# A change to a kernel

A Trainium2 kernel in Tile for eight cores. Each change is traced through the code before it is run; then its result is given, and at the end why.

## The inputs

From the reference program:

~~~python
kernel_name = 'mk_recurrent_d1_jaxref_r8_e9e358'
_drawn_inputs = setup_float32
def setup_float32(seed: int=0):
    np.random.seed(seed)
    _w = jnp.asarray
    def _L0_attn_setup():
        import jax, jax.numpy as jnp
        import numpy as np
        D_MODEL = 128
        NUM_HEADS = 16
        HEAD_DIM = D_MODEL // NUM_HEADS
        WINDOW = 128
        SCALE = HEAD_DIM ** (-0.5)
        key = jax.random.key(0)
        ks = jax.random.split(key, 5)
        B, S = (2, 256)
        x = jax.random.normal(ks[0], (B, S, D_MODEL), dtype=jnp.float32)
        init = lambda k: jax.random.normal(k, (D_MODEL, D_MODEL), dtype=jnp.float32) * D_MODEL ** (-0.5)
        return {'x': x, 'Wq': init(ks[1]), 'Wk': init(ks[2]), 'Wv': init(ks[3]), 'Wo': init(ks[4])}
    _L0_attn_in = _L0_attn_setup()
    def _L0_ffn_setup():
        import jax, jax.numpy as jnp
        import numpy as np
        E, D, F = (8, 128, 512)
        B, S = (4, 256)
        def _layernorm(x, g, b, eps=1e-05):
            mu = jnp.mean(x, axis=-1, keepdims=True)
            var = jnp.var(x, axis=-1, keepdims=True)
            return (x - mu) * jax.lax.rsqrt(var + eps) * g + b
        key = jax.random.key(0)
        ks = jax.random.split(key, 5)
        return {'input_features': jax.random.normal(ks[0], (B, S, D), jnp.float32), 'centroids': jax.random.normal(ks[1], (E, D), jnp.float32) * 0.1, 'ln_g': jnp.ones((E, D), jnp.float32), 'ln_b': jnp.zeros((E, D), jnp.float32), 'w1': jax.random.normal(ks[2], (E, F, D), jnp.float32) * (1.0 / np.sqrt(D).astype(np.float32)), 'b1': jnp.zeros((E, F), jnp.float32), 'w2': jax.random.normal(ks[3], (E, D, F), jnp.float32) * (1.0 / np.sqrt(F).astype(np.float32)), 'b2': jnp.zeros((E, D), jnp.float32)}
    _L0_ffn_in = _L0_ffn_setup()
    _d = {'L0_attn_x': _L0_attn_in['x'], 'L0_attn_Wq': _L0_attn_in['Wq'], 'L0_attn_Wk': _L0_attn_in['Wk'], 'L0_attn_Wv': _L0_attn_in['Wv'], 'L0_attn_Wo': _L0_attn_in['Wo'], 'L0_ffn_centroids': _L0_ffn_in['centroids'], 'L0_ffn_ln_g': _L0_ffn_in['ln_g'], 'L0_ffn_ln_b': _L0_ffn_in['ln_b'], 'L0_ffn_w1': _L0_ffn_in['w1'], 'L0_ffn_b1': _L0_ffn_in['b1'], 'L0_ffn_w2': _L0_ffn_in['w2'], 'L0_ffn_b2': _L0_ffn_in['b2']}
    _x0 = _d['L0_attn_x']
    _d['L0_attn_x'] = jax.random.normal(jax.random.fold_in(jax.random.key(0), 1), (4, 512, 128), dtype=_x0.dtype)
    del _x0
    return _d
def setup_float32(seed=0):
    import zlib
    import numpy as np
    out = dict(_drawn_inputs(seed))
    spreads = {'L0_ffn_ln_g': (1.0, 0.6),
     'L0_ffn_ln_b': (0.0, 0.8),
     'L0_ffn_b1': (0.0, 0.8),
     'L0_ffn_b2': (0.0, 0.8)}
    factors = {}
    for name, (base, spread) in spreads.items():
        noise = np.random.default_rng([zlib.crc32(name.encode()), seed]).standard_normal(out[name].shape)
        drawn = base * np.exp(spread * noise) if base else spread * noise
        out[name] = jnp.asarray(drawn.astype(out[name].dtype))
    for name, factor in factors.items():
        out[name] = (out[name] * factor).astype(out[name].dtype)
    return out
def setup_inputs():
    return {k: jnp.asarray(v).astype(jnp.bfloat16) for k, v in setup_float32(0).items()}
~~~

## The kernel

This version passes the check below.

~~~python
import numpy as np
import ml_dtypes
import concourse.bass as bass
from concourse import mybir
from concourse.libnrt import PhysicalAddress, logical_to_physical_core_id
from concourse.replica_groups import get_dma_mask_from_physical
from concourse.kernels.custom_comms.mesh import tile_mesh_allgather_device
BF = mybir.dt.bfloat16
F32 = mybir.dt.float32
U32 = mybir.dt.uint32
I32 = mybir.dt.int32
ALU = mybir.AluOpType
ACTF = mybir.ActivationFunctionType
AX = mybir.AxisListType
EPS = 1e-5
SCALE = 8.0 ** -0.5
BIG = 1e30
CAP = 64
SAFE = 64.0
GROUPS = [list(range(8))]
def input_shard_spec():
    all8 = ("core_a", "core_b", "hbm")
    return {
        "L0_attn_x": (("core_a", "core_b"), None, None),
        "L0_ffn_ln_g": (all8, None),
        "L0_ffn_ln_b": (all8, None),
        "L0_ffn_w1": (all8, None, None),
        "L0_ffn_b1": (all8, None),
        "L0_ffn_w2": (all8, None, None),
    }
def kernel(tc, ins, outs):
    nc = tc.nc
    x = ins["L0_attn_x"]
    out = outs[0]
    eye = np.eye(128, dtype=np.float32)
    k_np = np.zeros((128, 476), np.float32)
    k_np[:, 0:128] = eye
    k_np[:, 128:256] = eye[::-1]
    for p in range(128):
        k_np[p, 256 + (p // 8) % 4] = 1.0
    k_np[:, 260:268] = np.arange(8)
    k_np[:, 268:284] = np.tile(256 * np.arange(8), 2)
    k_np[:, 332:460] = np.triu(np.ones((128, 128)))
    for p in range(128):
        k_np[p, 460 + p // 8] = 1.0
    s_row = (256 * np.arange(8)[:, None] + np.arange(1, CAP + 1)[None, :]).reshape(1, 512)
    s_np = np.zeros((128, 644), np.float32)
    s_np[:, 0:512] = s_row
    s_np[:, 512:516] = s_row.reshape(4, 128).T
    s_np[:, 516:644] = eye
    c_s = nc.inline_tensor(s_np.astype(np.float16), name="c_slots")
    c_k = nc.inline_tensor(k_np.astype(ml_dtypes.bfloat16), name="c_const")
    nc.scalar.preload_act_table_set("natural_log_exp_and_others")
    with (
        tc.tile_pool(name="sb", bufs=1) as sb,
        tc.tile_pool(name="wp", bufs=10) as wkp,
        tc.tile_pool(name="wh", bufs=4) as wkh,
        tc.psum_pool(name="ps", bufs=1) as ps,
    ):
        def pair(tag, shape, dt, name):
            return ps.tile(shape, dt, name=name, tag=tag)
        def bank(tag, shape, dt, name):
            return ps.tile(shape, dt, name=name, tag=tag)
        x4 = sb.tile([128, 4, 128], BF, name="x4")
        nc.sync.dma_start(out=x4[:], in_=x[0].rearrange("(k p) d -> p k d", p=128))
        cid = sb.tile([128, 476], BF, name="cid")
        nc.scalar.dma_start(out=cid[:], in_=c_k[:, :])
        ident = cid[:, 0:128]
        base = cid[:, 268:284]
        tri = cid[:, 332:460]
        heads = cid[:, 460:476]
        wnat = sb.tile([128, 4, 128], BF, name="wnat")
        nc.sync.dma_start(out=wnat[:, 1, :], in_=ins["L0_attn_Wk"][:, :])
        nc.scalar.dma_start(out=wnat[:, 0, :], in_=ins["L0_attn_Wq"][:, :])
        w1n = sb.tile([128, 4, 128], BF, name="w1n")
        nc.sync.dma_start(out=w1n[:].rearrange("p c d -> p (c d)"), in_=ins["L0_ffn_w1"][0].rearrange("(p c) d -> p (c d)", c=4))
        w2n = sb.tile([128, 512], BF, name="w2n")
        nc.scalar.dma_start(out=w2n[:], in_=ins["L0_ffn_w2"][0])
        nc.sync.dma_start(out=wnat[:, 2, :], in_=ins["L0_attn_Wv"][:, :])
        nc.sync.dma_start(out=wnat[:, 3, :], in_=ins["L0_attn_Wo"][:, :])
        F16 = mybir.dt.float16
        kc = sb.tile([128, 644], F16, name="kc")
        nc.sync.dma_start(out=kc[:], in_=c_s[:, :])
        keys = kc[:, 0:512]
        gb = sb.tile([128, 2], BF, name="gb")
        nc.gpsimd.dma_start(out=gb[:, 0:1], in_=ins["L0_ffn_ln_g"][0].rearrange("(p o) -> p o", o=1))
        nc.gpsimd.dma_start(out=gb[:, 1:2], in_=ins["L0_ffn_ln_b"][0].rearrange("(p o) -> p o", o=1))
        b1r = sb.tile([128, 512], BF, name="b1r")
        nc.vector.memset(b1r[:], 0.0)
        nc.gpsimd.dma_start(out=b1r[0:1, :], in_=ins["L0_ffn_b1"][:, :])
        cent = sb.tile([128, 128], BF, name="cent")
        nc.vector.memset(cent[:], 0.0)
        nc.gpsimd.dma_start(out=cent[0:8, :], in_=ins["L0_ffn_centroids"][:, :])
        b2n = sb.tile([128, 128], BF, name="b2n")
        nc.vector.memset(b2n[:], 0.0)
        nc.gpsimd.dma_start(out=b2n[0:8, :], in_=ins["L0_ffn_b2"][:, :])
        E = mybir.EngineType
        order = tc.manual_schedule(engines={E.PE, E.Activation, E.DVE, E.Pool})
        order.__enter__()
        zeros = sb.tile([128, 512], BF, name="zeros")
        nc.vector.memset(zeros[:], 0.0)
        warm = bank("y", [128, 512], F32, "warm")
        for i in range(7):
            nc.tensor.matmul(warm[:], lhsT=zeros[:, 0:128], rhs=zeros[:], start=True, stop=True, skip_group_check=True)
        vh = nc.vector.partition_id() % 2
        sh = nc.sync.partition_id() % 2
        xe = sb.tile([128, 256], BF, name="xe")
        nc.sync.dma_start(out=xe[0:64, :], in_=x[0][bass.ds(sh * 384, 128), :].rearrange("(p t) d -> p (t d)", t=2))
        nc.sync.dma_start(out=xe[64:128, :], in_=x[0][bass.ds(sh * 128 + 128, 128), :].rearrange("(p t) d -> p (t d)", t=2))
        ones = sb.tile([128, 128], BF, name="ones")
        nc.vector.memset(ones[:], 1.0)
        on128 = sb.tile([128, 128], BF, name="on128")
        nc.vector.memset(on128[:], 1.0 / 128.0)
        vaug = sb.tile([128, 3, 16, 9], BF, name="vaug")
        nc.vector.memset(vaug[:, :, :, 8:9], 1.0)
        every = sb.tile([128, 7, 256], BF, name="every")
        nc.vector.memset(every[:], 0.0)
        xa = x4[:, bass.ds(vh * 3, 1), :].rearrange("p o d -> p (o d)")
        xb_ = x4[:, bass.ds(vh + 1, 1), :].rearrange("p o d -> p (o d)")
        xc = x4[:, bass.ds(2 - vh, 1), :].rearrange("p o d -> p (o d)")
        xs = [xa, xb_, xc]
        st = sb.tile([128, 3, 6], F32, name="st")
        mv = sb.tile([128, 3, 2], F32, name="mv")
        vv = sb.tile([128, 5], F32, name="vv")
        rr = sb.tile([128, 5], F32, name="rr")
        half = sb.tile([128, 3], F32, name="half")
        nc.vector.memset(half[:, 0:1], -0.5)
        nc.vector.memset(half[:, 1:3], 0.5)
        z = sb.tile([128, 3, 128], BF, name="z")
        zr = sb.tile([128, 384], BF, name="zr")
        zw = pair("c", [128, 1024], F32, "zw")
        zps = zw[:, 0:512].bitcast(BF)
        wf = zw[:, 512:1024]
        wt = sb.tile([128, 3, 128], BF, name="wt")
        aps = pair("b", [128, 2048], BF, "aps")
        cf = sb.tile([128, 12], F32, name="cf")
        ij = sb.tile([128, 128], BF, name="ij")
        kT = sb.tile([128, 384], BF, name="kT")
        qb = sb.tile([128, 256], BF, name="qb")
        qm = sb.tile([128, 4, 256], BF, name="qm")
        w1t = sb.tile([128, 512], BF, name="w1t")
        wsend1 = sb.tile([128, 512], BF, name="wsend1")
        wsend2 = sb.tile([128, 512], BF, name="wsend2")
        def normal(b, r):
            nc.vector.tensor_scalar(out=z[:, b, :], in0=xs[b], scalar1=mv[:, b, 0:1], scalar2=rr[:, r:r + 1], op0=ALU.subtract, op1=ALU.mult)
        gbf = sb.tile([128, 2], F32, name="gbf")
        nc.gpsimd.tensor_copy(gbf[:], gb[:])
        gn = sb.tile([128, 1], F32, name="gn")
        nc.gpsimd.tensor_scalar(out=gn[:], in0=gbf[:, 1:2], scalar1=gbf[:, 0:1], scalar2=1.0 / 128.0, op0=ALU.subtract, op1=ALU.mult)
        mone = sb.tile([128, 256], BF, name="mone")
        nc.gpsimd.affine_select(out=mone[:, 128:256], in_=ones[:], pattern=[[1, 128]], base=0, channel_multiplier=-1, compare_op=ALU.is_ge, fill=0.0)
        nc.gpsimd.affine_select(out=mone[:, 0:128], in_=ones[:], pattern=[[-1, 128]], base=0, channel_multiplier=1, compare_op=ALU.is_ge, fill=0.0)
        wgt = sb.tile([128, 2, 128], BF, name="wgt")
        nc.gpsimd.memset(wgt[:], 0.0)
        fold = sb.tile([128, 128], BF, name="fold")
        nc.gpsimd.tensor_scalar(out=fold[:], in0=ident, scalar1=gbf[:, 0:1], scalar2=gn[:], op0=ALU.mult, op1=ALU.add)
        for i in range(2):
            nc.tensor.transpose(aps[:, i * 128:(i + 1) * 128], wnat[:, i, :], ident)
        wps = pair("a", [128, 2048], BF, "wps")
        for c in range(4):
            nc.tensor.transpose(wps[:, c * 128:(c + 1) * 128], w1n[:, c, :], ident)
        for b in range(2):
            nc.vector.bn_stats(st[:, b, :], xs[b])
        for b in range(2):
            nc.vector.bn_aggr(mv[:, b, :], st[:, b, :])
        nc.vector.tensor_scalar_add(vv[:, 0:2], mv[:, 0:2, 1], EPS)
        nc.vector.tensor_scalar(out=vv[:, 2:4], in0=mv[:, 0:2, 1], scalar1=1.0 + EPS, scalar2=EPS + EPS * EPS, op0=ALU.mult, op1=ALU.add)
        nc.scalar.activation(rr[:, 0:4], vv[:, 0:4], ACTF.Ln)
        nc.scalar.activation(rr[:, 0:4], rr[:, 0:4], ACTF.Exp, scale=-0.5)
        nc.scalar.preload_act_table_set("exp_and_others")
        nc.vector.tensor_copy(ij[:], cid[:, bass.ds(vh * 128, 128)])
        nc.vector.tensor_copy(cf[:], cid[:, 256:268])
        normal(0, 0)
        normal(1, 1)
        for b in range(2):
            nc.tensor.transpose(zps[:, b * 128:(b + 1) * 128], z[:, b, :], ij[:])
        nc.vector.tensor_copy(wt[:, 0:2, :].rearrange("p a b -> p (a b)"), aps[:, 0:256])
        nc.vector.bn_stats(st[:, 2, :], xs[2])
        for b in range(2):
            nc.tensor.transpose(aps[:, 512 + b * 128:640 + b * 128], z[:, b, :], ident)
        nc.tensor.transpose(aps[:, 768:896], cent[:], ident)
        nc.tensor.transpose(aps[:, 256:384], wnat[:, 2, :], ident)
        w2v = w2n[:].rearrange("d (p c) -> d c p", c=4)
        nc.vector.tensor_copy(zr[:, 0:256], zps[:, 0:256])
        nc.vector.bn_aggr(mv[:, 2, :], st[:, 2, :])
        zn = sb.tile([128, 256], BF, name="zn")
        nc.vector.tensor_copy(zn[:], aps[:, 512:768])
        nc.vector.tensor_scalar_add(vv[:, 4:5], mv[:, 2, 1:2], EPS)
        nc.gpsimd.tensor_tensor(out=rr[:, 4:5], in0=vv[:, 4:5], in1=half[:, 0:1], op=ALU.pow)
        rat = sb.tile([128, 2], F32, name="rat")
        centT = sb.tile([128, 8], BF, name="centT")
        nc.vector.tensor_copy(centT[:], aps[:, 768:776])
        qps = bank("o", [128, 512], F32, "qps")
        kps = bank("y", [128, 512], F32, "kps")
        nc.tensor.matmul(qps[:, 0:256], lhsT=wt[:, 0, :], rhs=zr[:, 0:256], start=True, stop=True)
        nc.tensor.matmul(kps[:, 0:256], lhsT=wt[:, 1, :], rhs=zr[:, 0:256], start=True, stop=True)
        nc.scalar.copy(w1t[:], wps[:, 0:512])
        nc.vector.tensor_scalar(out=qm[:, 0, :], in0=qps[:, 0:256], scalar1=cf[:, 0:1], scalar2=None, op0=ALU.mult)
        nc.scalar.copy(kT[:, 0:256], kps[:, 0:256])
        nc.tensor.matmul(wf, lhsT=fold[:], rhs=w1t[:], start=True, stop=False)
        nc.tensor.matmul(wf.rearrange("d (c p) -> d c p", c=4), lhsT=on128[:], rhs=b1r[:].rearrange("o (p c) -> o c p", c=4), start=False, stop=True)
        nc.scalar.copy(wsend1[:], wf)
        normal(2, 4)
        nc.vector.tensor_copy(qb[:], qps[:, 0:256])
        wot = sb.tile([128, 128], BF, name="wot")
        sqk = sb.tile([128, 384], BF, name="sqk")
        sqq = sb.tile([128, 256], BF, name="sqq")
        def qmask(m):
            nc.vector.tensor_scalar(out=qm[:, m, :], in0=qb[:], scalar1=cf[:, m:m + 1], scalar2=None, op0=ALU.mult)
        def squares_k():
            nc.vector.tensor_tensor(out=sqk[:], in0=kT[:], in1=kT[:], op=ALU.mult)
        wall1 = sb.tile([128, 8, 512], BF, name="wall1")
        wall2 = sb.tile([128, 8, 512], BF, name="wall2")
        coll = tc.collective(replica_groups=GROUPS, shared_outs=[wall1[:], wall2[:]], sems=2)
        cw = coll.__enter__()
        def send1():
            return cw.remote_dma_broadcast_einops(wall1[:], wsend1[:], remote_sem=cw.sems[0], repeat="R p f -> S p R f")
        def send2(i1):
            i2 = cw.remote_dma_broadcast_einops(wall2[:], wsend2[:], remote_sem=cw.sems[1], repeat="R p f -> S p R f")
            cw.wait_inc(cw.sems[0], i1, acquire=[wall1[:]])
            cw.wait_inc(cw.sems[1], i2, acquire=[wall2[:]])
            coll.__exit__(None, None, None)
        opened = []
        def pv(P, gi, c0, kb, qb, h):
            nc.tensor.matmul(ops[:, qb * 144 + h * 9:qb * 144 + h * 9 + 9], lhsT=P[:, gi, c0:c0 + 128], rhs=vaug[:, kb, h, :],
                             start=not opened, stop=False, skip_group_check=True)
            opened.append(1)
        def keep_ge(ap, sign, n):
            nc.gpsimd.affine_select(out=ap, in_=ap, pattern=[[0, n], [-sign, 128]], base=0, channel_multiplier=sign,
                                    compare_op=ALU.is_ge, fill=0.0)
        def less_max(S, gi, c0, qb, h, nm):
            nc.tensor.matmul(S[:, gi, c0:c0 + 128], lhsT=nm[:, qb, h:h + 1].to_broadcast([128, 128]), rhs=ident, start=False, stop=True, skip_group_check=True)
        class Unit:
            def __init__(self, kind, gp, m=None):
                self.kind, self.gp, self.m = kind, gp, m
                self.heads = (lambda gi, mm: 4 * (2 * gp + gi) + mm)
            def mm(self, tag, nm=None):
                S = self.S = pair(tag, [128, 2, 512], F32, "S")
                gp, m = self.gp, self.m
                kw = dict(stop=(nm is None), skip_group_check=True)
                if self.kind == "ab":
                    for kb in range(2):
                        for gi in range(2):
                            r = slice(32 * (2 * gp + gi), 32 * (2 * gp + gi) + 32)
                            nc.tensor.matmul(S[:, gi, kb * 256:kb * 256 + 256], lhsT=kT[r, kb * 128:kb * 128 + 128], rhs=qm[r, m, :], start=True, **kw)
                            for qb_ in range(2 if nm is not None else 0):
                                less_max(S, gi, kb * 256 + qb_ * 128, qb_, self.heads(gi, m), nm)
                else:
                    for m in range(4):
                        for gi in range(2):
                            r = slice(32 * (2 * gp + gi), 32 * (2 * gp + gi) + 32)
                            nc.tensor.matmul(S[:, gi, m * 128:m * 128 + 128], lhsT=kT[r, 256:384], rhs=qm[r, m, 128:256], start=True, **kw)
                            if nm is not None:
                                less_max(S, gi, m * 128, 1, self.heads(gi, m), nm)
            def exp(self):
                self.P = wkp.tile([128, 2, 512], BF, name="P")
                nc.scalar.activation(self.P[:], self.S[:], ACTF.Exp, scale=SCALE)
            def mask(self, dve=False):
                P = self.P
                if dve:
                    nc.vector.tensor_tensor(out=P[:, :, 128:384], in0=P[:, :, 128:384], in1=mone[:].unsqueeze(1).to_broadcast([128, 2, 256]), op=ALU.mult)
                    return
                if self.kind == "ab":
                    keep_ge(P[:, :, 128:256], 1, 2)
                    keep_ge(P[:, :, 256:384], -1, 2)
                else:
                    keep_ge(P[:].rearrange("p g (m q) -> p (g m) q", m=4), -1, 8)
            def pv(self):
                P = self.P
                for gi in range(2):
                    if self.kind == "ab":
                        h = self.heads(gi, self.m)
                        pv(P, gi, 0, 0, 0, h)
                        pv(P, gi, 384, 1, 1, h)
                        pv(P, gi, 128, 0, 1, h)
                        pv(P, gi, 256, 1, 0, h)
                    else:
                        for m in range(4):
                            pv(P, gi, m * 128, 2, 1, self.heads(gi, m))
            def all(self, tag, nm):
                self.mm(tag, nm)
                self.exp()
                self.mask()
                self.pv()
        bad = sb.tile([128, 4], F32, name="bad")
        bmax = sb.tile([1, 2], F32, name="bmax")
        badb = sb.tile([128, 2], BF, name="badb")
        flag = sb.tile([1, 1], I32, name="flag")
        def squares_q():
            nc.vector.tensor_tensor(out=sqq[:], in0=qb[:], in1=qb[:], op=ALU.mult)
        def bound_mm(aff):
            for i, src in enumerate([sqk[:, 0:128], sqk[:, 128:256], sqk[:, 256:384], sqq[:, 0:128], sqq[:, 128:256]]):
                nc.tensor.matmul(aff[:, 16 * i:16 + 16 * i], lhsT=src, rhs=heads, start=True, stop=True, skip_group_check=True)
        def bound(aff):
            nc.vector.tensor_reduce(out=bad[:, 0:1], in_=aff[:, 0:48], op=ALU.max, axis=AX.X)
            nc.vector.tensor_reduce(out=bad[:, 1:2], in_=aff[:, 48:80], op=ALU.max, axis=AX.X)
        def overflow():
            nc.vector.scalar_tensor_tensor(out=pos[:], in0=mif[:], scalar=-256.0, in1=key[:], op0=ALU.mult, op1=ALU.add)
            nc.vector.tensor_reduce(out=bad[:, 2:3], in_=pos[:], op=ALU.max, axis=AX.X)
            nc.vector.tensor_scalar(out=bad[:, 3:4], in0=bad[:, 2:3], scalar1=CAP + 0.5, scalar2=1e15, op0=ALU.is_gt, op1=ALU.mult)
            nc.vector.tensor_scalar(out=badb[:], in0=bad[:, 0:2], scalar1=bad[:, 3:4], scalar2=None, op0=ALU.add)
        def late_mm():
            lps = pair("a", [128, 1024], F32, "lps")
            bound_mm(lps)
            for b in range(2):
                nc.tensor.matmul(lps[:, 256 + b * 128:384 + b * 128], lhsT=wgt[:, b, :], rhs=ident, start=True, stop=True, skip_group_check=True)
                nc.tensor.matmul(lps[:, 512 + b * 128:640 + b * 128], lhsT=keyh[:, b:b + 1].to_broadcast([128, 128]), rhs=kc[:, 516:644], start=True, stop=True, skip_group_check=True)
            return lps
        def late2_mm():
            for b in range(2):
                nc.tensor.matmul(sps[:, 512 + b * 128:640 + b * 128], lhsT=badb[:, b:b + 1].to_broadcast([128, 128]), rhs=ident, start=True, stop=True, skip_group_check=True)
        def vproj():
            vps = bank("o", [128, 512], F32, "vps")
            for b in range(3):
                nc.tensor.matmul(vps[:, b * 128:(b + 1) * 128], lhsT=zr[:, b * 128:(b + 1) * 128], rhs=wt[:, 2, :], start=True, stop=True)
            nc.tensor.matmul(vps[:, 384:512], lhsT=wt[:, 1, :], rhs=zr[:, 256:384], start=True, stop=True)
            return vps
        def vcopy(vps):
            nc.scalar.copy(vaug[:, :, :, 0:8], vps[:, 0:384].rearrange("p (b h c) -> p b h c", b=3, h=16))
        mx = sb.tile([128, 2, 8], F32, name="mx")
        mi = sb.tile([128, 2, 8], U32, name="mi")
        al = sb.tile([128, 2], F32, name="al")
        mif = sb.tile([128, 2], F32, name="mif")
        oneh = sb.tile([128, 2, 8], BF, name="oneh")
        wgT = sb.tile([128, 256], BF, name="wgT")
        ra = sb.tile([128, 2], F32, name="ra")
        u1 = sb.tile([128, 2, 128], BF, name="u1")
        posm = sb.tile([128, 2, 8], F32, name="posm")
        key = sb.tile([128, 2], F32, name="key")
        pos = sb.tile([128, 2], F32, name="pos")
        sel = sb.tile([128, 2, 8, 64], BF, name="sel")
        selT = sb.tile([128, 4, 256], BF, name="selT")
        keyh = sb.tile([128, 2], F16, name="keyh")
        krow = sb.tile([128, 256], F16, name="krow")
        kcol = sb.tile([128, 4], F32, name="kcol")
        nc.gpsimd.tensor_copy(kcol[:], kc[:, 512:516])
        usl = sb.tile([128, 512], BF, name="usl")
        iota8 = cf[:, 4:12].unsqueeze(1).to_broadcast([128, 2, 8])
        def aff_mm():
            aff = bank("y", [128, 512], F32, "aff")
            for b in range(2):
                nc.tensor.matmul(aff[:, b * 8:(b + 1) * 8], lhsT=zn[:, b * 128:(b + 1) * 128], rhs=centT[:], start=True, stop=True)
            return aff
        def route1(aff):
            nc.tensor.matmul(aff[:, 16:32], lhsT=ident, rhs=base, start=True, stop=False, skip_group_check=True)
            nc.tensor.matmul(aff[:, 16:24], lhsT=tri, rhs=oneh[:, 0, :], start=False, stop=True, skip_group_check=True)
            nc.tensor.matmul(aff[:, 24:32], lhsT=ones[:], rhs=oneh[:, 0, :], start=False, stop=False, skip_group_check=True)
            nc.tensor.matmul(aff[:, 24:32], lhsT=tri, rhs=oneh[:, 1, :], start=False, stop=True, skip_group_check=True)
        def route2(aff):
            nc.vector.tensor_tensor(out=posm[:], in0=aff[:, 16:32].rearrange("p (b e) -> p b e", b=2), in1=oneh[:], op=ALU.mult)
            nc.vector.tensor_reduce(out=key[:], in_=posm[:], op=ALU.max, axis=AX.X)
        def route4():
            for b in range(2):
                nc.vector.tensor_scalar(out=sel[:, b].rearrange("p e s -> p (e s)"), in0=keys, scalar1=key[:, b:b + 1], scalar2=None, op0=ALU.is_equal)
        def slots_mm():
            for b in range(2):
                nc.tensor.matmul(ups[:], lhsT=u1[:, b, :], rhs=sel[:, b].rearrange("p e s -> p (e s)"), start=(b == 0), stop=(b == 1))
        def slots(ups):
            nc.vector.tensor_copy(usl[:], ups[:])
        def selt(*slices):
            for q in slices:
                nc.vector.tensor_scalar(out=selT[:, q], in0=krow[:], scalar1=kcol[:, q:q + 1], scalar2=None, op0=ALU.is_equal)
        def expert1(hp, c):
                for e in range(8):
                    nc.tensor.matmul(hp[:, e * 64:(e + 1) * 64], lhsT=wall1[:, e, c * 128:(c + 1) * 128], rhs=usl[:, e * 64:(e + 1) * 64], start=True, stop=True)
        def relu(hp):
            hT = wkh.tile([128, 512], BF, name="hT")
            nc.vector.tensor_scalar_max(hT[:], hp[:, 0:512], 0.0)
            return hT
        def expert2(hT, c):
                for e in range(8):
                    o = 64 * (e % 2)
                    nc.tensor.matmul(yacc[o:o + 64, e // 2, :], lhsT=hT[:, e * 64:(e + 1) * 64], rhs=wall2[:, e, c * 128:(c + 1) * 128],
                                     start=(c == 0 and e < 2), stop=False, skip_group_check=True)
        rl = sb.tile([128, 2, 16], F32, name="rl")
        on = sb.tile([128, 2, 16, 8], BF, name="on")
        oT = sb.tile([128, 256], BF, name="oT")
        ysl = sb.tile([128, 4, 128], BF, name="ysl")
        th = sb.tile([128, 256], F32, name="th")
        w = sb.tile([128, 256], F32, name="w")
        gt = sb.tile([128, 256], BF, name="gt")
        res = sb.tile([128, 256], BF, name="res")
        def normalize():
            nc.vector.reciprocal(rl[:], ov[:, :, :, 8])
            nc.vector.tensor_tensor(out=on[:], in0=ov[:, :, :, 0:8], in1=rl[:].unsqueeze(3).to_broadcast([128, 2, 16, 8]), op=ALU.mult)
        def mix():
            otps = pair("b", [128, 2048], BF, "otps")
            for b in range(2):
                nc.tensor.transpose(otps[:, b * 128:(b + 1) * 128], on[:, b].rearrange("p h c -> p (h c)"), ij[:])
            nc.vector.tensor_copy(oT[:], otps[:, 0:256])
        def spin(n):
            for i in range(n):
                nc.tensor.matmul(ops[:, 384:512], lhsT=zeros[:, 0:128], rhs=zeros[:, 0:128], start=False, stop=False, skip_group_check=True)
        def zero(t):
            nc.tensor.matmul(t, lhsT=zeros[:, 0:128], rhs=zeros[:], start=True, stop=True, skip_group_check=True)
        def y_mm():
            for t in range(2):
                y = yps[:, t * 128:(t + 1) * 128]
                nc.tensor.matmul(y, lhsT=zn[:, t:256:2], rhs=ident, start=(t == 0), stop=False, skip_group_check=True)
                nc.tensor.matmul(y, lhsT=wgT[:, t:256:2], rhs=b2n[:], start=False, stop=False, skip_group_check=True)
        def y_late():
            for t in range(2):
                y = yps[:, t * 128:(t + 1) * 128]
                for q in range(4):
                    nc.tensor.matmul(y, lhsT=selT[:, q, t:256:2], rhs=ysl[:, q, :], start=False, stop=(q == 3), skip_group_check=True)
        def gate():
            nc.scalar.activation(th[:], yps[:, 0:256], ACTF.Tanh, scale=0.5)
            nc.vector.scalar_tensor_tensor(out=w[:], in0=th[:], scalar=1.0, in1=yps[:, 0:256], op0=ALU.add, op1=ALU.mult)
        def project():
            for t in range(2):
                nc.tensor.matmul(sps[:, t * 128:(t + 1) * 128], lhsT=oT[:, t:256:2], rhs=wot[:], start=True, stop=True)
        def combine():
            nc.vector.scalar_tensor_tensor(out=gt[:], in0=sps[:, 0:256], scalar=0.5, in1=w[:], op0=ALU.mult, op1=ALU.mult)
            nc.vector.tensor_tensor(out=res[:], in0=gt[:], in1=xe[:], op=ALU.add)
        U = [Unit("ab", 0, 0), Unit("ab", 1, 0), Unit("ab", 0, 1), Unit("ab", 1, 1), Unit("ab", 0, 2), Unit("ab", 0, 3),
             Unit("c", 0), Unit("c", 1), Unit("ab", 1, 2), Unit("ab", 1, 3)]
        i1 = send1()
        nc.gpsimd.tensor_tensor(out=rat[:], in0=vv[:, 0:2], in1=half[:, 1:3], op=ALU.pow)
        nc.gpsimd.tensor_tensor(out=rat[:], in0=rat[:], in1=rr[:, 2:4], op=ALU.mult)
        U[0].mm("a")
        U[0].exp()
        aff = aff_mm()
        nc.tensor.transpose(aps[:, 896:1024], z[:, 2, :], ij[:])
        for c in range(4):
            nc.tensor.transpose(aps[:, 1024 + c * 128:1152 + c * 128], w2v[:, c, :], ident)
        U[1].mm("c")
        for b in range(2):
            nc.vector.max(mx[:, b, :], aff[:, b * 8:(b + 1) * 8])
        nc.scalar.activation(al[:], mx[:, :, 0], ACTF.Tanh, scale=0.5)
        U[1].exp()
        for b in range(2):
            nc.vector.max_index(mi[:, b, :], mx[:, b, :], aff[:, b * 8:(b + 1) * 8])
        nc.vector.tensor_copy(zr[:, 256:384], aps[:, 896:1024])
        nc.vector.tensor_copy(mif[:], mi[:, :, 0])
        nc.vector.tensor_copy(wt[:, 2, :], aps[:, 256:384])
        nc.vector.tensor_tensor(out=oneh[:], in0=iota8, in1=mif[:].unsqueeze(2).to_broadcast([128, 2, 8]), op=ALU.is_equal)
        qmask(1)
        nc.vector.tensor_copy(wsend2[:], aps[:, 1024:1536])
        nc.gpsimd.tensor_scalar(out=al[:], in0=al[:], scalar1=0.5, scalar2=0.5, op0=ALU.mult, op1=ALU.add)
        nc.gpsimd.tensor_tensor(out=ra[:], in0=rat[:], in1=al[:], op=ALU.mult)
        def gated(b, eng):
            eng.tensor_scalar(out=u1[:, b, :], in0=z[:, b, :], scalar1=ra[:, b:b + 1], scalar2=al[:, b:b + 1], op0=ALU.mult, op1=ALU.add)
        gated(0, nc.gpsimd)
        send2(i1)
        U[0].mask()
        vps = vproj()
        vcopy(vps)
        route1(aff)
        U[2].mm("b")
        U[2].exp()
        route2(aff)
        U[3].mm("a")
        U[3].exp()
        route4()
        gated(1, nc.vector)
        nc.vector.tensor_copy(kT[:, 256:384], vps[:, 384:512])
        nc.gpsimd.tensor_tensor(out=wgt[:, :, 0:8], in0=oneh[:], in1=al[:].unsqueeze(2).to_broadcast([128, 2, 8]), op=ALU.mult)
        nc.gpsimd.tensor_copy(keyh[:], key[:])
        U[1].mask()
        ups = bank("y", [128, 512], F32, "ups")
        qmask(2)
        qmask(3)
        for i in range(2):
            zero(ups[:])
        slots_mm()
        U[4].mm("c")
        U[4].exp()
        U[5].mm("b")
        U[5].exp()
        slots(ups)
        squares_k()
        squares_q()
        ops = bank("o", [128, 512], F32, "ops")
        ov = ops[:, 0:288].rearrange("p (b h c) -> p b h c", b=2, h=16)
        U[0].pv()
        U[2].mask()
        U[3].mask()
        U[4].mask()
        U[5].mask()
        h0 = bank("y", [128, 512], F32, "hp")
        expert1(h0, 0)
        t0 = relu(h0)
        lps = late_mm()
        nc.vector.tensor_copy(wgT[:], lps[:, 256:512])
        nc.vector.tensor_copy(krow[:], lps[:, 512:768])
        bound(lps)
        U[1].pv()
        U[2].pv()
        U[6].mm("c")
        U[6].exp()
        h2 = bank("y", [128, 512], F32, "hp")
        expert1(h2, 2)
        t2 = relu(h2)
        U[3].pv()
        U[7].mm("b")
        U[7].exp()
        h1 = pair("a", [128, 1024], F32, "hp")
        expert1(h1, 1)
        t1 = relu(h1)
        U[6].mask()
        U[7].mask()
        U[4].pv()
        U[8].mm("c")
        U[8].exp()
        yacc = bank("y", [128, 4, 128], F32, "yacc")
        expert2(t0, 0)
        expert2(t2, 2)
        U[9].mm("b")
        U[9].exp()
        U[8].mask()
        h3 = pair("a", [128, 1024], F32, "hp")
        expert1(h3, 3)
        overflow()
        selt(0, 1)
        t3 = relu(h3)
        expert2(t1, 1)
        U[5].pv()
        U[6].pv()
        expert2(t3, 3)
        selt(2)
        U[9].mask(dve=True)
        selt(3)
        yps = pair("c", [128, 1024], F32, "yps")
        nc.scalar.copy(ysl[:], yacc[:])
        for i in range(7, 10):
            U[i].pv()
        sps = pair("a", [128, 1024], F32, "sps")
        late2_mm()
        wops = sps[:, 768:1024].bitcast(BF)
        nc.tensor.transpose(wops[:, 0:128], wnat[:, 3, :], ident)
        nc.scalar.copy(wot[:], wops[:, 0:128])
        y_mm()
        normalize()
        nc.vector.tensor_reduce(out=bmax[:], in_=sps[0:1, 512:768].rearrange("o (i t) -> o i t", i=2), op=ALU.max, axis=AX.X)
        nc.vector.tensor_scalar(out=flag[:], in0=bmax[:, 0:1], scalar1=bmax[:, 1:2], scalar2=(SAFE / SCALE) ** 2, op0=ALU.mult, op1=ALU.is_gt)
        y_late()
        mix()
        gate()
        project()
        rv = nc.values_load(flag[0:1, 0:1], engines=(E.PE, E.Activation, E.DVE, E.Pool), min_val=0, max_val=1)
        with tc.If(rv > 0) as cond:
            nl = sb.tile([128, 128], BF, name="nl")
            nu = sb.tile([128, 128], BF, name="nu")
            na = sb.tile([128, 128], BF, name="na")
            cz = sb.tile([128, 128], BF, name="cz")
            nc.gpsimd.memset(cz[:], 0.0)
            nc.gpsimd.memset(na[:], -BIG)
            nc.gpsimd.affine_select(out=nl[:], in_=cz[:], pattern=[[-1, 128]], base=0, channel_multiplier=1, compare_op=ALU.is_ge, fill=-BIG)
            nc.gpsimd.affine_select(out=nu[:], in_=cz[:], pattern=[[1, 128]], base=0, channel_multiplier=-1, compare_op=ALU.is_ge, fill=-BIG)
            mm = sb.tile([128, 2, 16], F32, name="mm")
            nm = sb.tile([128, 2, 16], BF, name="nm")
            mk = dict(skip_group_check=True)
            for h in range(16):
                m, r = h % 4, slice(32 * (h // 4), 32 * (h // 4) + 32)
                S = pair("b", [128, 2, 512], F32, "S")
                nc.tensor.matmul(S[:, 0, 256:384], lhsT=ident, rhs=na[:], start=True, stop=True, **mk)
                nc.tensor.matmul(S[:, 0, 0:256], lhsT=qm[r, m, 0:128], rhs=kT[r, 0:256], start=True, stop=False, **mk)
                nc.tensor.matmul(S[:, 0, 128:256], lhsT=ident, rhs=nl[:], start=False, stop=True, **mk)
                nc.tensor.matmul(S[:, 1, 0:384], lhsT=qm[r, m, 128:256], rhs=kT[r, 0:384], start=True, stop=False, **mk)
                nc.tensor.matmul(S[:, 1, 0:128], lhsT=ident, rhs=nu[:], start=False, stop=False, **mk)
                nc.tensor.matmul(S[:, 1, 256:384], lhsT=ident, rhs=nl[:], start=False, stop=True, **mk)
                nc.vector.tensor_reduce(out=mm[:, :, h], in_=S[:, :, 0:384], op=ALU.max, axis=AX.X)
            nc.vector.tensor_scalar(out=nm[:], in0=mm[:], scalar1=-1.0, scalar2=None, op0=ALU.mult)
            zero(ops[:])
            for m in range(4):
                for gp in range(2):
                    Unit("ab", gp, m).all("b", nm)
            for gp in range(2):
                Unit("c", gp).all("b", nm)
            normalize()
            mix()
            project()
            lost = sb.tile([128, 2, 8], BF, name="lost")
            full = sb.tile([128, 2], F32, name="full")
            nc.vector.tensor_scalar(out=full[:], in0=pos[:], scalar1=CAP + 0.5, scalar2=None, op0=ALU.is_gt)
            nc.vector.tensor_tensor(out=lost[:], in0=oneh[:], in1=full[:].unsqueeze(2).to_broadcast([128, 2, 8]), op=ALU.mult)
            tp2 = pair("b", [128, 2048], BF, "tp2")
            for b in range(2):
                nc.tensor.transpose(tp2[:, b * 128:(b + 1) * 128], u1[:, b, :], ident)
                nc.tensor.transpose(tp2[0:8, 256 + b * 128:384 + b * 128], lost[:, b, :], ident)
            uT = sb.tile([128, 256], BF, name="uT")
            ng = sb.tile([128, 256], BF, name="ng")
            nc.vector.tensor_copy(uT[:], tp2[:, 0:256])
            nc.vector.memset(ng[:], 0.0)
            nc.vector.tensor_scalar(out=ng[0:8, :], in0=tp2[0:8, 256:512], scalar1=BIG, scalar2=BIG, op0=ALU.mult, op1=ALU.subtract)
            for e in range(8):
                H = pair("b", [128, 4, 256], F32, "H")
                for c in range(4):
                    nc.tensor.matmul(H[:, c, :], lhsT=ident[:, e:e + 1].to_broadcast([128, 128]), rhs=ng[:], start=True, stop=False)
                    nc.tensor.matmul(H[:, c, :], lhsT=wall1[:, e, c * 128:(c + 1) * 128], rhs=uT[:], start=False, stop=True)
                hL = wkp.tile([128, 4, 256], BF, name="P")
                nc.vector.tensor_scalar_max(hL[:], H[:], 0.0)
                for c in range(4):
                    for t in range(2):
                        nc.tensor.matmul(yps[:, t * 128:(t + 1) * 128], lhsT=hL[:, c, t:256:2], rhs=wall2[:, e, c * 128:(c + 1) * 128],
                                         start=False, stop=False, skip_group_check=True)
            gate()
            combine()
        with cond.Else():
            combine()
        order.__exit__(None, None, None)
        with tc.collective(replica_groups=GROUPS, shared_outs=[every[:]], sems=1, stream="out") as cc_:
            recv = cc_.sems[0]
            for arm in tc.SwitchCoreId([mybir.EngineType.Pool], n=512):
                rank = arm.logical % 8
                dst = PhysicalAddress.from_phys(
                    logical_to_physical_core_id(arm.logical - rank, arm.node_id_4), node_id=arm.node_id_4)
                if rank != 0:
                    mask = get_dma_mask_from_physical(arm.pa.phys, dst.phys)
                    for b in range(2):
                        d = 64 * (b ^ (rank & 1))
                        cc_.remote_dma(every[d:d + 64, rank - 1, :], res[64 * b:64 * b + 64, :], remote_sem=recv, dma_engine_mask=mask,
                                       pid=dst.pnc, routing_id=dst.rid)
                else:
                    cc_.wait_entry_barrier(synchronizes=[every[:]])
                    n_inc = 0
                    for r in range(1, 8):
                        src = logical_to_physical_core_id(arm.logical + r, arm.node_id_4)
                        n_inc += 2 * bin(get_dma_mask_from_physical(src, arm.pa.phys)).count("1")
                    cc_.wait_inc(recv, n_inc, acquire=[every[:]])
        orow = out[:, :, :].rearrange("a s d -> (a s) d").rearrange("(k p t) d -> p k (t d)", p=128, t=2)
        nc.scalar.dma_start(out=orow[:, 0, :], in_=res[:])
        nc.sync.dma_start(out=orow[:, 1:8, :], in_=every[:])
~~~

## The check

Each version is built for the chip and then run in the instruction-level simulator with its race detector on. The run must end, and the outputs must be finite and agree with the reference within bounds. A version can fail by a data race, a semaphore race, a deadlock, NaN or inf, wrong values, a read of memory that it has not written, or a refusal by the build. The simulator fills memory that was never written with NaN and refuses most reads of bytes that still belong to an earlier tile. Tile gives a tile its slot at its first write; tiles of one tag take their slots in the order in which the code first writes them, while other ready work may be reordered; a deadlock over slots is found when the kernel is built.

## Change 1, to the kernel above

~~~diff
--- before.py
+++ after.py
@@ -284,7 +284,7 @@
                 self.pv()
         bad = sb.tile([128, 4], F32, name="bad")
         bmax = sb.tile([1, 2], F32, name="bmax")
-        badb = sb.tile([128, 2], BF, name="badb")
+        badb = sb.tile([128, 2], F32, name="badb")
         flag = sb.tile([1, 1], I32, name="flag")
         def squares_q():
             nc.vector.tensor_tensor(out=sqq[:], in0=qb[:], in1=qb[:], op=ALU.mult)
@@ -299,6 +299,9 @@
             nc.vector.tensor_reduce(out=bad[:, 2:3], in_=pos[:], op=ALU.max, axis=AX.X)
             nc.vector.tensor_scalar(out=bad[:, 3:4], in0=bad[:, 2:3], scalar1=CAP + 0.5, scalar2=1e15, op0=ALU.is_gt, op1=ALU.mult)
             nc.vector.tensor_scalar(out=badb[:], in0=bad[:, 0:2], scalar1=bad[:, 3:4], scalar2=None, op0=ALU.add)
+        def check():
+            nc.gpsimd.tensor_reduce(out=bmax[:], in_=badb[:], op=ALU.max, axis=AX.C)
+            nc.gpsimd.tensor_scalar(out=flag[:], in0=bmax[:, 0:1], scalar1=bmax[:, 1:2], scalar2=(SAFE / SCALE) ** 2, op0=ALU.mult, op1=ALU.is_gt)
         def late_mm():
             lps = pair("a", [128, 1024], F32, "lps")
             bound_mm(lps)
@@ -306,9 +309,6 @@
                 nc.tensor.matmul(lps[:, 256 + b * 128:384 + b * 128], lhsT=wgt[:, b, :], rhs=ident, start=True, stop=True, skip_group_check=True)
                 nc.tensor.matmul(lps[:, 512 + b * 128:640 + b * 128], lhsT=keyh[:, b:b + 1].to_broadcast([128, 128]), rhs=kc[:, 516:644], start=True, stop=True, skip_group_check=True)
             return lps
-        def late2_mm():
-            for b in range(2):
-                nc.tensor.matmul(sps[:, 512 + b * 128:640 + b * 128], lhsT=badb[:, b:b + 1].to_broadcast([128, 128]), rhs=ident, start=True, stop=True, skip_group_check=True)
         def vproj():
             vps = bank("o", [128, 512], F32, "vps")
             for b in range(3):
@@ -504,19 +504,20 @@
         U[8].exp()
         yacc = bank("y", [128, 4, 128], F32, "yacc")
         expert2(t0, 0)
-        expert2(t2, 2)
+        h3 = pair("a", [128, 1024], F32, "hp")
+        expert1(h3, 3)
         U[9].mm("b")
         U[9].exp()
         U[8].mask()
-        h3 = pair("a", [128, 1024], F32, "hp")
-        expert1(h3, 3)
+        check()
         overflow()
+        t3 = relu(h3)
         selt(0, 1)
-        t3 = relu(h3)
+        expert2(t2, 2)
         expert2(t1, 1)
+        expert2(t3, 3)
         U[5].pv()
         U[6].pv()
-        expert2(t3, 3)
         selt(2)
         U[9].mask(dve=True)
         selt(3)
@@ -525,14 +526,11 @@
         for i in range(7, 10):
             U[i].pv()
         sps = pair("a", [128, 1024], F32, "sps")
-        late2_mm()
         wops = sps[:, 768:1024].bitcast(BF)
         nc.tensor.transpose(wops[:, 0:128], wnat[:, 3, :], ident)
         nc.scalar.copy(wot[:], wops[:, 0:128])
         y_mm()
         normalize()
-        nc.vector.tensor_reduce(out=bmax[:], in_=sps[0:1, 512:768].rearrange("o (i t) -> o i t", i=2), op=ALU.max, axis=AX.X)
-        nc.vector.tensor_scalar(out=flag[:], in0=bmax[:, 0:1], scalar1=bmax[:, 1:2], scalar2=(SAFE / SCALE) ** 2, op0=ALU.mult, op1=ALU.is_gt)
         y_late()
         mix()
         gate()
~~~

### Trace

1. The hunks in order.
 - `badb` changes from BF to F32, `[128, 2]`, 8 bytes per partition in pool `sb`.
 - A new function `check()` issues two Pool instructions: `tensor_reduce` of `badb` into `bmax`, then `tensor_scalar` of `bmax` into `flag`.
 - `late2_mm`, two matmuls into `sps[:, 512:768]`, is removed.
 - In the body, `h3` and `expert1(h3, 3)` move up, before `U[9]`. `expert2(t2, 2)` and `expert2(t3, 3)` move. `t3 = relu(h3)` comes before `selt(0, 1)`. `check()` is called on the line before `overflow()`.
 - The call of `late2_mm()` and the two DVE lines that made `bmax` and `flag` from `sps` are removed.

2. `badb` as F32. The writer is `tensor_scalar(out=badb[:], in0=bad[:, 0:2], scalar1=bad[:, 3:4], ...)` with F32 inputs. Its old reader was a matmul against bf16 `ident`; that reader is gone, so no dtype mix is left. The growth is 4 bytes per partition.

3. Operands of `check()`. All of `badb`, `bmax` and `flag` are in SBUF, so the Trainium skill's rule in the PSUM page that GpSimd cannot touch PSUM is kept. The reduce goes along the partition axis, `[128, 2]` to `[1, 2]`, and the skill's GPSIMD page gives that reduction to this engine. `flag` is `[1, 1]`, with F32 pointer scalar `bmax[:, 1:2]`, in0 of one partition. Shapes agree.

4. Who writes `badb` before `check()` reads it? Search by name. The tile is made by `badb = sb.tile([128, 2], F32, name="badb")`, with no memset. `bound(lps)` writes `bad[:, 0:1]` and `bad[:, 1:2]`, a different tile. The only write of `badb` is the last line of `overflow()`. The body reads:
 `U[8].mask()`, `check()`, `overflow()`.
 Function definitions write nothing; the instructions are recorded when called. So the reduce on `badb` is recorded first, and the write on DVE second.

5. Could Tile turn that order round? Dependencies follow from the access history in code order. At the reduce, `badb` has no earlier writer, so no read-after-write edge exists. The later DVE write gets a write-after-read edge on the Pool reduce, which fixes the read first. `manual_schedule` also lists Pool and DVE. No loop makes a second pass in which an earlier `overflow()` could have filled the tile: the body is straight-line and both calls occur once. The read therefore meets 8 bytes per partition that nobody has written, on every schedule. The tile even lacks a slot, since a slot is given at the first write.

6. What follows from the value? The reduce would deliver it to `bmax`, then `flag`, then `values_load`. But the read itself comes first, and it is a fault of its own before any NaN could reach an output.

7. Does moving `h3` upset tag "a"? Order on that tag: `lps`, `h1`, `h3`, `sps`. `h1` is last read by `t1 = relu(h1)`, which comes before `h3`. `h3` is last read by `t3 = relu(h3)`, before `sps` is first written. `U[8].mm("c")` and `U[9].mm("b")` use other tags. No cycle.

8. `yacc` order is now t0, t2, t1, t3. `start=(c == 0 and e < 2)` is true only for c = 0 with e = 0 and e = 1, still first; those clear the two partition halves of the bank. At c = 2, 1 and 3 all is start=False, so sums accumulate. `wkh` has 4 buffers for four `hT` tiles: no reuse. `ysl` is copied after all four.

9. `sps` without `late2_mm`. Its first write is now the transpose through `wops`, columns 768:1024 seen as BF; `project` writes 0:256 with start=True. Columns 512:768 have no reader left, since the two DVE lines went too. `combine` reads 0:256 only.

10. `flag` is loaded after `project()` by `values_load`; its writer on Pool is earlier in code, so that edge exists.

11. Weighing: the moves of `h3`, `expert2` and the removal around `sps` close. The call order in step 4 does not: `badb` is read before its only write, with certainty. The forecast is a failure as a read of never-written memory; a refusal at build time for lack of a slot is a smaller possibility, and NaN further on would come only after the read.

Verdict before the run: it reads memory that it has not written, or goes out of bounds (chance of passing: 3 in 100).

### Result

The version read memory that it had not written, or went out of bounds.

~~~text
concourse.bass_interp.WorkerFailure: Worker process crashed during simulation: 2 (exit code 1), 3 (exit code 1), 4 (exit code 1), 5 (exit code 1), 6 (exit code 1), 7 (exit code 1), 8 (exit code 1)
Worker 2 raised RuntimeError: Attempt to read data for sbuf tensor badb_251 (id: 53) accessed memory that's uninitialized
(The other workers' errors are in this exception's `raised`, and on stderr.)
~~~

## Trying a fix

Steps 4 and 5 found this fault. Worker 2's message names `badb_251`, the `badb` tile that the Pool reduce in `check()` reads while `overflow()` is still to be called. The repair has to record the writer first, so the two calls swap places.

~~~diff
--- before.py
+++ after.py
@@ -510,6 +510,6 @@
         U[9].exp()
         U[8].mask()
+        overflow()
         check()
-        overflow()
         t3 = relu(h3)
         selt(0, 1)
~~~

The last line of `overflow()` now writes all of `badb`, and the Pool reduce gets a dependency on it. `bad[:, 0:2]` comes from the earlier `bound(lps)`, and `pos` needs only `mif` and `key`, so no wait closes a cycle. What remains is a fault the first one hid: the simulator might refuse the Pool reduce along `AX.C` or the Pool `is_gt` with an I32 output. Both look ordinary, so passing is likely. Chance of passing: 88 in 100.

The patched version passed the check.

The pass confirms that the patched version, with writer before reader, builds and runs with outputs in bounds; it was not run on a chip. No run tested the moves of `h3` and `expert2` alone. The patch cures the fault: the Pool reduce now waits for the DVE write, an order the data needs. No part of the change is given up. By the code, `check()` could also stand later, anywhere after `overflow()` and before `values_load`; that was not run.

## Why change 1 failed

The rule comes from the stated check: a version can fail by a read of memory that it has not written, and here the Pool reduce's read of `badb` is refused. Tile takes dependencies from code order, so a producer recorded later cannot serve the read. In the first kernel `overflow()` stands before `late2_mm()`, so `badb` was written before its reader was recorded. A chip would be harmed (not run): by the code, `flag` would come from leftover bytes, so `tc.If(rv > 0)` would choose its arm without regard to the softmax bound or the slot overflow.

The trace in hindsight. The forecast before the first run was right. Step 4 decided it, by setting the only write against the call order; step 5 rightly excluded a rescue by scheduling.

Step 7 is false in its list: "Order on that tag: `lps`, `h1`, `h3`, `sps`". Tag "a" also carries `wps`, and the S tiles of `U[0].mm("a")` and `U[3].mm("a")`, all before `lps`, so seven tiles in the main body. The part from `lps` on is right, and its conclusion stands.

Step 5's remark that the tile "even lacks a slot" did not become a build refusal: the simulator ran and reported the read. The patched version's pass also bears out, in the simulator, the moves that steps 7 to 9 closed, as parts of one whole.

To carry over. When a read is moved or newly called, find the writers of the bytes it reads and confirm that their calls come earlier in the code and cover those bytes, since Tile builds the dependencies from that order.
